# A change to a kernel

A Trainium2 kernel in Tile for eight cores. Each change is traced through the code before it is run; then its result is given, and at the end why.

## The inputs

From the reference program:

~~~python
kernel_name = 'mk_sandwich_d1_jaxref_r4_7fc7d1'
_drawn_inputs = setup_float32
def setup_float32(seed: int=0):
    np.random.seed(seed)
    _w = jnp.asarray
    def _L0_attn_setup():
        import jax, jax.numpy as jnp
        import numpy as np
        B, S, D = (2, 512, 256)
        H = 16
        HD = D // H
        SCALE = HD ** (-0.5)
        key = jax.random.key(0)
        ks = jax.random.split(key, 9)
        init = lambda k, shape: jax.random.normal(k, shape, dtype=jnp.float32) * (1.0 / np.sqrt(shape[-1]))
        return {'x': jax.random.normal(ks[0], (B, S, D), dtype=jnp.float32), 'wq': init(ks[1], (D, D)), 'bq': jnp.zeros((D,), jnp.float32), 'wk': init(ks[2], (D, D)), 'bk': jnp.zeros((D,), jnp.float32), 'wv': init(ks[3], (D, D)), 'bv': jnp.zeros((D,), jnp.float32), 'wo': init(ks[4], (D, D)), 'bo': jnp.zeros((D,), jnp.float32)}
    _L0_attn_in = _L0_attn_setup()
    def _L0_ffn_setup():
        import jax, jax.numpy as jnp
        import numpy as np
        TOP_K = 2
        key = jax.random.key(0)
        ks = jax.random.split(key, 6)
        B, S, D, E = (8, 1024, 256, 8)
        s = 1.0 / np.sqrt(D)
        return {'x': jax.random.normal(ks[0], (B, S, D), dtype=jnp.float32), 'Wr': jax.random.normal(ks[1], (D, E), dtype=jnp.float32) * s, 'br': jnp.zeros((E,), dtype=jnp.float32), 'W1': jax.random.normal(ks[2], (E, D, D), dtype=jnp.float32) * s, 'b1': jnp.zeros((E, D), dtype=jnp.float32), 'W2': jax.random.normal(ks[3], (E, D, D), dtype=jnp.float32) * s, 'b2': jnp.zeros((E, D), dtype=jnp.float32)}
    _L0_ffn_in = _L0_ffn_setup()
    _d = {'L0_attn_x': _L0_attn_in['x'], 'L0_attn_wq': _L0_attn_in['wq'], 'L0_attn_bq': _L0_attn_in['bq'], 'L0_attn_wk': _L0_attn_in['wk'], 'L0_attn_bk': _L0_attn_in['bk'], 'L0_attn_wv': _L0_attn_in['wv'], 'L0_attn_bv': _L0_attn_in['bv'], 'L0_attn_wo': _L0_attn_in['wo'], 'L0_attn_bo': _L0_attn_in['bo'], 'L0_ffn_Wr': _L0_ffn_in['Wr'], 'L0_ffn_br': _L0_ffn_in['br'], 'L0_ffn_W1': _L0_ffn_in['W1'], 'L0_ffn_b1': _L0_ffn_in['b1'], 'L0_ffn_W2': _L0_ffn_in['W2'], 'L0_ffn_b2': _L0_ffn_in['b2']}
    _x0 = _d['L0_attn_x']
    _d['L0_attn_x'] = jax.random.normal(jax.random.fold_in(jax.random.key(0), 1), (4, 2048, 256), dtype=_x0.dtype)
    del _x0
    return _d
def setup_float32(seed=0):
    import zlib
    import numpy as np
    out = dict(_drawn_inputs(seed))
    spreads = {'L0_attn_bq': (0.0, 0.1),
     'L0_attn_bk': (0.0, 0.1),
     'L0_attn_bv': (0.0, 0.1),
     'L0_attn_bo': (0.0, 0.1),
     'L0_ffn_br': (0.0, 0.1),
     'L0_ffn_b1': (0.0, 0.1),
     'L0_ffn_b2': (0.0, 0.1)}
    factors = {}
    for name, (base, spread) in spreads.items():
        noise = np.random.default_rng([zlib.crc32(name.encode()), seed]).standard_normal(out[name].shape)
        drawn = base * np.exp(spread * noise) if base else spread * noise
        out[name] = jnp.asarray(drawn.astype(out[name].dtype))
    for name, factor in factors.items():
        out[name] = (out[name] * factor).astype(out[name].dtype)
    return out
def setup_inputs():
    return {k: jnp.asarray(v).astype(jnp.bfloat16) for k, v in setup_float32(0).items()}
~~~

## The kernel

This version passes the check below.

~~~python
import contextlib
from collections import deque
import ml_dtypes
import numpy as np
import concourse.bass as bass
import concourse.tile as tile
from concourse import mybir
from concourse.masks import make_identity
BF = mybir.dt.bfloat16
F32 = mybir.dt.float32
U32 = mybir.dt.uint32
ACTF = mybir.ActivationFunctionType
ALU = mybir.AluOpType
PSUM = bass.MemoryType.PSUM
ENG = mybir.EngineType
D = 256
H = 16
NU = 8
EPS = 1e-5
SBANKS = 3
SEGMENTS = [[0], [1, 2, 3, 4], [5, 6, 7]]
PHASES = [[0, 1, 2, 3, 4, 5], [6], [7]]
SENDS = [[0, 1, 2, 3, 4, 5], [6, 7]]
BIG = 3.0e38
def input_shard_spec():
    return {"L0_attn_x": (("core_a", "core_b"), None, None)}
def score_tiles():
    tiles, rot = [], 0
    for seg in SEGMENTS:
        streams = []
        for r in range(4):
            pieces = []
            for u in seg:
                for g in range(4):
                    pieces.append((u, 2 * u, 4 * g + r, 128, 0))
                for g in range(4):
                    pieces.append((u, 2 * u + 1, 4 * g + r, 64, 64))
                for j in range(2 * u):
                    for g in range(4):
                        pieces.append((u, j, 4 * g + r, 128, 0))
            banks, cur, used = [], [], 0
            for pc in pieces:
                if used + pc[3] > 512:
                    banks.append(cur)
                    cur, used = [], 0
                cur.append((used, pc))
                used += pc[3]
            banks.append(cur)
            streams.append(banks)
        order = []
        for i in range(max(len(s) for s in streams)):
            for r in range(4):
                if i < len(streams[r]):
                    order.append((r, streams[r][i]))
        tiles += [order[i : i + SBANKS] for i in range(0, len(order), SBANKS)]
    return tiles
def kernel(tc, ins, outs):
    nc = tc.nc
    out = outs[0]
    xs = ins["L0_attn_x"][0]
    with contextlib.ExitStack() as st:
        const = st.enter_context(tc.tile_pool(name="const", bufs=1))
        work = st.enter_context(tc.tile_pool(name="work", bufs=3))
        ppool = st.enter_context(tc.tile_pool(name="ppool", bufs=6))
        ps_s = st.enter_context(tc.tile_pool(name="ps_s", bufs=2, space=PSUM))
        ps_o = st.enter_context(tc.tile_pool(name="ps_o", bufs=1, space=PSUM))
        ps_m = st.enter_context(tc.tile_pool(name="ps_m", bufs=1, space=PSUM))
        st.enter_context(tc.manual_schedule(engines={ENG.PE, ENG.Activation, ENG.DVE, ENG.Pool}))
        xw = [const.tile([128, 2, D], BF, name=f"xw{i}") for i in range(8)]
        def load_x(i):
            src = xs[256 * i : 256 * i + 256, :]
            nc.sync.dma_start(out=xw[i][:], in_=src.rearrange("(j q) d -> q j d", q=128))
        wraw = {nm: const.tile([128, 2, D], BF, name=nm) for nm in ("wq", "wk", "wv", "wo")}
        def load_w(eng, nm):
            eng.dma_start(out=wraw[nm][:], in_=ins[f"L0_attn_{nm}"].rearrange("(k p) n -> p k n", p=128))
        braw = const.tile([1, 2, D], BF, name="braw")
        bv_bc = const.tile([128, D], BF, name="bv_bc")
        bo_bc = const.tile([128, D], BF, name="bo_bc")
        xown = const.tile([128, NU, D], BF, name="xown")
        x0row = const.tile([1, D], BF, name="x0row")
        wr_b = const.tile([128, 2, 8], BF, name="wr_b")
        br_b = const.tile([1, 8], BF, name="br_b")
        maskc = const.tile([128, 64], BF, name="maskc")
        load_w(nc.scalar, "wk")
        load_x(0)
        load_w(nc.sync, "wq")
        nc.gpsimd.dma_start(out=braw[:, 0, :], in_=ins["L0_attn_bq"][None, :])
        nc.gpsimd.dma_start(out=braw[:, 1, :], in_=ins["L0_attn_bk"][None, :])
        load_x(1)
        load_w(nc.sync, "wv")
        nc.sync.dma_start(out=bv_bc[:], in_=ins["L0_attn_bv"][None, :].to_broadcast([128, D]))
        k_ = np.arange(128)[:, None]
        q_ = np.arange(64)[None, :]
        mtab = np.stack([np.where(k_ <= q_, BIG, 0.0), np.where(k_ - 64 <= q_, BIG, 0.0)])
        mtab = nc.inline_tensor(mtab.astype(ml_dtypes.bfloat16), name="mtab")
        p_pe = nc.tensor.partition_id() % 2
        p_sp = nc.sync.partition_id() % 2
        nc.sync.dma_start(out=maskc[:], in_=mtab[bass.ds(p_sp, 1), :, :].rearrange("a p o -> p (a o)"))
        for i in range(2, 8):
            load_x(i)
        for v in range(2):
            src = xs.rearrange("(u s) d -> s u d", s=256)[bass.ds(p_sp * 64 + 128 * v, 64), :, :]
            nc.sync.dma_start(out=xown[64 * v : 64 * v + 64, :, :], in_=src)
        load_w(nc.sync, "wo")
        nc.sync.dma_start(out=bo_bc[:], in_=ins["L0_attn_bo"][None, :].to_broadcast([128, D]))
        nc.sync.dma_start(out=x0row[:], in_=xs[0:1, :])
        nc.sync.dma_start(out=wr_b[:], in_=ins["L0_ffn_Wr"].rearrange("(k p) n -> p k n", p=128))
        nc.sync.dma_start(out=br_b[:], in_=ins["L0_ffn_br"][None, :])
        one1 = const.tile([1, 1], F32, name="one1")
        nc.vector.memset(one1[:], 1.0)
        actw = const.tile([1, 1], F32, name="actw")
        nc.scalar.activation(actw[:], one1[:], ACTF.Exp)
        zer = const.tile([128, 512], BF, name="zer")
        nc.vector.memset(zer[:], 0.0)
        wpad = {nm: const.tile([128, 2, 4, 4, 32], BF, name=nm + "p") for nm in ("wk", "wq")}
        nc.vector.memset(wpad["wk"][:], 0.0)
        nc.vector.memset(wpad["wq"][:], 0.0)
        brow = const.tile([1, 2, 4, 4, 32], BF, name="brow")
        nc.gpsimd.memset(brow[:], 0.0)
        nc.gpsimd.memset(brow[:, 1, :, :, 16:17], 1.0)
        mhalf = const.tile([128, 8], F32, name="mhalf")
        nc.gpsimd.memset(mhalf[:], -0.5)
        one1b = const.tile([1, 1], BF, name="one1b")
        nc.gpsimd.memset(one1b[:], 1.0)
        ident = const.tile([128, 128], BF, name="ident")
        make_identity(nc, ident[:])
        idle = ps_s.tile([128, SBANKS, 512], F32, name="s_ps", tag="s")
        def dummy(n):
            for i in range(n):
                nc.tensor.matmul(idle[:, 0, :], lhsT=zer[:, 0:128], rhs=zer[:], start=True, stop=True)
        dummy(9)
        for i, nm in ((1, "wk"), (0, "wq")):
            for kd in range(2):
                nc.scalar.copy(
                    wpad[nm][:, kd, :, :, 0:16],
                    wraw[nm][:, kd, :].rearrange("p (g h e) -> p g h e", g=4, h=4),
                )
            nc.scalar.copy(
                brow[:, i, :, :, 0:16], braw[:, i, :].rearrange("o (g h e) -> o g h e", g=4, h=4)
            )
        bqk = const.tile([128, 2, 4], F32, name="bqk")
        def bias_cols():
            bps = ps_m.tile([128, 8], F32, name="bps", tag="m")
            for i in range(2):
                for g in range(4):
                    nc.tensor.matmul(
                        bps[:, i * 4 + g : i * 4 + g + 1],
                        lhsT=brow[:, i, g, :, :].rearrange("o h e -> o (h e)"),
                        rhs=one1b[:],
                        start=True,
                        stop=True,
                    )
            nc.vector.tensor_copy(bqk[:].rearrange("p a g -> p (a g)"), bps[:])
        def rstd_of(mv, n, eps=EPS):
            P = mv.shape[0]
            ve = work.tile([P, n], F32, name="ve", tag=f"ve{P}_{n}")
            rs = work.tile([P, n], F32, name="rs", tag=f"rs{P}_{n}")
            nc.gpsimd.tensor_scalar(ve[:], mv[:, :, 1], eps, None, ALU.add)
            nc.gpsimd.tensor_tensor(rs[:], ve[:], mhalf[0:P, 0:n], ALU.pow)
            return rs
        def stats(src_list):
            P = src_list[0].shape[0]
            n = len(src_list)
            mv = work.tile([P, n, 2], F32, name="mv", tag=f"mv{P}_{n}")
            for i, s in enumerate(src_list):
                bs = work.tile([P, 6], F32, name="bs", tag=f"bs{P}")
                nc.vector.bn_stats(bs[:], s)
                nc.vector.bn_aggr(mv[:, i, :], bs[:])
            return mv
        startup = [True, 0]
        def misc(shape, dt, name):
            startup[1] ^= 1
            if startup[0] and startup[1]:
                return ps_o.tile(shape, dt, name=name, tag="o")
            return ps_m.tile(shape, dt, name=name, tag="m")
        KT = [const.tile([128, 4, 256], BF, name=f"KT{i}") for i in range(8)]
        QT = [const.tile([128, 4, 128], BF, name=f"QT{i}") for i in range(8)]
        VA = [const.tile([128, 2, H, 32], BF, name=f"VA{i}") for i in range(8)]
        def project(i):
            mv = stats([xw[i][:, 0, :], xw[i][:, 1, :]])
            rs = rstd_of(mv, 2)
            yield 2, 0
            xn = work.tile([128, 2, D], BF, name="xn")
            for t in range(2):
                nc.vector.tensor_scalar(
                    xn[:, t, :], xw[i][:, t, :], mv[:, t, 0:1], rs[:, t : t + 1], ALU.subtract, ALU.mult
                )
            nc.gpsimd.memset(VA[i][:, :, :, 16:32], 1.0)
            yield 1, 1.0
            tp = misc([128, 2, 256], BF, "tp")
            for kd in range(2):
                for t in range(2):
                    nc.tensor.transpose(
                        tp[:, kd, t * 128 : t * 128 + 128], xn[:, t, kd * 128 : kd * 128 + 128], ident[:]
                    )
            xT = work.tile([128, 2, 256], BF, name="xT")
            nc.vector.tensor_copy(xT[:], tp[:])
            own = xT[:].rearrange("p k (t v q) -> p k t v q", t=2, v=2)
            yield 1, 1.1
            def k_mm(kp, g):
                for kd in range(2):
                    nc.tensor.matmul(
                        kp,
                        lhsT=wpad["wk"][:, kd, g, :, :].rearrange("p h e -> p (h e)"),
                        rhs=xT[:, kd, :],
                        start=kd == 0,
                        stop=kd == 1,
                    )
            def q_mm(qp):
                for g in range(4):
                    for kd in range(2):
                        nc.tensor.matmul(
                            qp[:, g, :].rearrange("p (t q) -> p t q", t=2),
                            lhsT=wpad["wq"][:, kd, g, :, :].rearrange("p h e -> p (h e)"),
                            rhs=own[:, kd, :, bass.ds(p_pe, 1), :].rearrange("p t a q -> p t (a q)"),
                            start=kd == 0,
                            stop=kd == 1,
                        )
            def k_evac(kp, g0, ng):
                nc.vector.tensor_tensor(
                    KT[i][:, g0 : g0 + ng, :],
                    kp,
                    bqk[:, 1, g0 : g0 + ng].unsqueeze(2).to_broadcast([128, ng, 256]),
                    ALU.add,
                )
            def q_evac(qp):
                nc.vector.tensor_tensor(
                    QT[i][:], qp, bqk[:, 0, :].unsqueeze(2).to_broadcast([128, 4, 128]), ALU.add
                )
            if i == 0:
                s = ps_s.tile([128, SBANKS, 512], F32, name="s_ps", tag="s")
                kp = s[:, 1:3, :].rearrange("p a (b t) -> p (a b) t", b=2)
                for g in (2, 3, 0, 1):
                    k_mm(kp[:, g, :], g)
                qp = s[:, 0, :].rearrange("p (g q) -> p g q", g=4)
                q_mm(qp)
                k_evac(kp[:, 2:4, :], 2, 2)
                for g in range(2):
                    nc.scalar.activation(
                        KT[i][:, g, :], kp[:, g, :], ACTF.Identity, bias=bqk[:, 1, g : g + 1]
                    )
                q_evac(qp)
            else:
                qp = misc([128, 4, 128], F32, "qp")
                q_mm(qp[:])
                q_evac(qp[:])
                for gp in range(2):
                    yield 1, 1.2
                    kp = misc([128, 2, 256], F32, "kp")
                    for g2 in range(2):
                        k_mm(kp[:, g2, :], gp * 2 + g2)
                    k_evac(kp[:], gp * 2, 2)
            yield 1, 1.2
            vp = misc([128, 2, 256], F32, "vp")
            for t in range(2):
                for kd in range(2):
                    nc.tensor.matmul(
                        vp[:, t, :],
                        lhsT=xT[:, kd, t * 128 : t * 128 + 128],
                        rhs=wraw["wv"][:, kd, :],
                        start=kd == 0,
                        stop=kd == 1,
                    )
            nc.vector.tensor_tensor(
                VA[i][:, :, :, 0:16],
                vp[:].rearrange("p t (h e) -> p t h e", h=H),
                bv_bc[:].rearrange("p (h e) -> p h e", h=H).unsqueeze(1).to_broadcast([128, 2, H, 16]),
                ALU.add,
            )
        W1 = [const.tile([128, 2, D], BF, name=f"W1_{k}") for k in range(2)]
        W2 = [const.tile([128, 2, D], BF, name=f"W2_{k}") for k in range(2)]
        b1c = const.tile([128, 2, 2], BF, name="b1c")
        b1f = const.tile([128, 2, 2], F32, name="b1f")
        b2r = const.tile([128, 2, D], BF, name="b2r")
        b2s = const.tile([128, D], F32, name="b2s")
        def cols_of(row):
            ps = ps_m.tile([128, 2], F32, name="colp", tag="m")
            for k in range(2):
                nc.tensor.matmul(
                    ps[:, k : k + 1], lhsT=row[:, k * 128 : k * 128 + 128], rhs=one1[:], start=True, stop=True
                )
            c = work.tile([128, 2], F32, name="colc")
            nc.vector.tensor_copy(c[:], ps[:])
            return c
        def row_times(cols, w, n):
            ps = ps_m.tile([1, n], F32, name="rowp", tag="m")
            for k in range(2):
                nc.tensor.matmul(ps[:], lhsT=cols[:, k : k + 1], rhs=w[:, k, :], start=k == 0, stop=k == 1)
            return ps
        def route():
            wv32 = const.tile([128, 2, D], F32, name="wv32")
            wo32 = const.tile([128, 2, D], F32, name="wo32")
            wr32 = const.tile([128, 2, 8], F32, name="wr32")
            nc.gpsimd.tensor_copy(wv32[:], wraw["wv"][:])
            nc.gpsimd.tensor_copy(wo32[:], wraw["wo"][:])
            nc.gpsimd.tensor_copy(wr32[:], wr_b[:])
            mv = stats([x0row[:]])
            rs = rstd_of(mv, 1)
            yield 2, 0
            xn0 = work.tile([1, D], F32, name="lnrow")
            nc.vector.tensor_scalar(xn0[:], x0row[:], mv[:, 0, 0:1], rs[:, 0:1], ALU.subtract, ALU.mult)
            yield 3, 0.7
            c = cols_of(xn0)
            yield 2, 0.7
            v0 = work.tile([1, D], F32, name="v0")
            nc.vector.tensor_tensor(v0[:], row_times(c, wv32, D)[:], bv_bc[0:1, :], ALU.add)
            yield 2, 0.7
            c = cols_of(v0)
            yield 2, 0.7
            y0 = work.tile([1, D], F32, name="y0")
            nc.vector.tensor_tensor(y0[:], row_times(c, wo32, D)[:], bo_bc[0:1, :], ALU.add)
            yield 1, 0
            mv = stats([y0[:]])
            rs = rstd_of(mv, 1)
            yield 2, 0
            l0 = work.tile([1, D], F32, name="lnrow")
            nc.vector.tensor_scalar(l0[:], y0[:], mv[:, 0, 0:1], rs[:, 0:1], ALU.subtract, ALU.mult)
            x1 = work.tile([1, D], F32, name="x10")
            nc.vector.tensor_tensor(x1[:], l0[:], x0row[:], ALU.add)
            mv = stats([x1[:]])
            rs = rstd_of(mv, 1)
            yield 2, 0
            l1 = work.tile([1, D], F32, name="lnrow")
            nc.vector.tensor_scalar(l1[:], x1[:], mv[:, 0, 0:1], rs[:, 0:1], ALU.subtract, ALU.mult)
            yield 3, 0.7
            c = cols_of(l1)
            yield 2, 0.7
            sc = work.tile([1, 8], F32, name="sc")
            nc.vector.tensor_tensor(sc[:], row_times(c, wr32, 8)[:], br_b[:], ALU.add)
            mx = work.tile([1, 8], F32, name="mx")
            ix = const.tile([1, 8], U32, name="ix")
            nc.vector.max_with_indices(mx[:], ix[:], sc[:])
            for k in range(2):
                e = nc.values_load(ix[0:1, k : k + 1], engines=[ENG.SP], min_val=0, max_val=7)
                nc.sync.dma_start(
                    out=W1[k][:],
                    in_=ins["L0_ffn_W1"][bass.ds(e, 1), :, :].rearrange("a (k p) n -> p (a k) n", p=128),
                )
                nc.sync.dma_start(
                    out=W2[k][:],
                    in_=ins["L0_ffn_W2"][bass.ds(e, 1), :, :].rearrange("a (k p) n -> p (a k) n", p=128),
                )
                nc.sync.dma_start(
                    out=b1c[:, k, :],
                    in_=ins["L0_ffn_b1"][bass.ds(e, 1), :].rearrange("a (k p) -> p (a k)", p=128),
                    allow_slow_non_contiguous=True,
                )
                nc.sync.dma_start(
                    out=b2r[:, k, :], in_=ins["L0_ffn_b2"][bass.ds(e, 1), :].to_broadcast([128, D])
                )
            yield 5, 0
            nc.gpsimd.tensor_copy(b1f[:], b1c[:])
            nc.gpsimd.tensor_tensor(b2s[:], b2r[:, 0, :], b2r[:, 1, :], ALU.add)
        tiles = score_tiles()
        nt = len(tiles)
        onat = [const.tile([128, D], BF, name=f"onat{u}") for u in range(NU)]
        npieces = [sum(1 for tl in tiles for _, b in tl for _, pc in b if pc[0] == u) for u in range(NU)]
        need_pair = [max(pc[0] for _, b in tl for _, pc in b) for tl in tiles]
        def emit_qk(t):
            ps = ps_s.tile([128, SBANKS, 512], F32, name="s_ps", tag="s")
            n = max(len(b) for _, b in tiles[t])
            for s in range(n):
                for bi, (r, bank) in enumerate(tiles[t]):
                    if s < len(bank):
                        off, (u, j, h, w, q0) = bank[s]
                        g = h // 4
                        nc.tensor.matmul(
                            ps[:, bi, off : off + w],
                            lhsT=KT[j // 2][32 * r : 32 * r + 32, g, (j % 2) * 128 : (j % 2) * 128 + 128],
                            rhs=QT[u][32 * r : 32 * r + 32, g, q0 : q0 + w],
                            start=True,
                            stop=True,
                        )
            return ps
        def emit_exp(t, ps):
            pt = ppool.tile([128, SBANKS, 512], BF, name="pt")
            fills = [sum(pc[3] for _, pc in bank) for _, bank in tiles[t]]
            if all(f == fills[0] for f in fills):
                nb, f = len(fills), fills[0]
                nc.scalar.activation(pt[:, 0:nb, 0:f], ps[:, 0:nb, 0:f], ACTF.Exp, scale=0.25)
            else:
                for bi, f in enumerate(fills):
                    nc.scalar.activation(pt[:, bi, 0:f], ps[:, bi, 0:f], ACTF.Exp, scale=0.25)
            return pt
        def emit_mask(t, pt):
            runs = []
            for bi, (r, bank) in enumerate(tiles[t]):
                mine_, i = [], 0
                while i < len(bank):
                    off, (u, j, h, w, q0) = bank[i]
                    n = 1
                    while i + n < len(bank) and bank[i + n][1][3] == w and bank[i + n][1][1] == j:
                        n += 1
                    if j >= 2 * u:
                        mine_.append((off, n, w))
                    i += n
                runs.append(mine_)
            if all(x == runs[0] for x in runs):
                todo = [(0, len(runs), x) for x in runs[0]]
            else:
                todo = [(bi, 1, x) for bi, xs_ in enumerate(runs) for x in xs_]
            for bi, nb, (off, n, w) in todo:
                v = pt[:, bi : bi + nb, off : off + n * w].rearrange("p b (n w) -> p b n w", w=w)[:, :, :, 0:64]
                m = maskc[:].unsqueeze(1).unsqueeze(1).to_broadcast([128, nb, n, 64])
                nc.vector.tensor_tensor(v, v, m, ALU.min)
        oacc = {}
        done = [0] * NU
        avq = deque()
        def emit_av(upto):
            while avq and avq[0][0] <= upto:
                cur = min(e[4][0] for e in avq)
                todo = [e for e in avq if e[0] <= upto and e[4][0] == cur]
                for e in todo:
                    avq.remove(e)
                    t, pt, bi, off, (u, j, h, w, q0) = e
                    if u not in oacc:
                        oacc[u] = ps_o.tile([128, H, 32], F32, name="oacc", tag="o")
                    nc.tensor.matmul(
                        oacc[u][q0 : q0 + w, h, :],
                        lhsT=pt[:, bi, off : off + w],
                        rhs=VA[j // 2][:, j % 2, h, :],
                        start=done[u] == 0,
                        stop=done[u] == npieces[u] - 1,
                        skip_group_check=True,
                    )
                    done[u] += 1
                if done[cur] < npieces[cur]:
                    return None
                return cur
            return None
        def normalise(u):
            rc = work.tile([128, H], F32, name="rc")
            nc.vector.reciprocal(rc[:], oacc[u][:, :, 16])
            nc.vector.tensor_tensor(
                onat[u][:].rearrange("p (h e) -> p h e", h=H),
                oacc[u][:, :, 0:16],
                rc[:].unsqueeze(2).to_broadcast([128, H, 16]),
                ALU.mult,
            )
        x1 = [const.tile([128, D], F32, name=f"x1_{u}") for u in range(NU)]
        phase_of = {u: (i, ph.index(u)) for i, ph in enumerate(PHASES) for u in ph}
        hin = [const.tile([128, 2, 128 * len(ph)], BF, name=f"hin{i}") for i, ph in enumerate(PHASES)]
        def transpose2(src, dst):
            tp = ps_m.tile([128, 2, 128], BF, name="tp2", tag="m")
            for k in range(2):
                nc.tensor.transpose(tp[:, k, :], src[:, k * 128 : k * 128 + 128], ident[:])
            nc.vector.tensor_copy(dst, tp[:])
        def post_attn(u):
            oT = work.tile([128, 2, 128], BF, name="oT")
            transpose2(onat[u], oT[:])
            yield 1, 0.9
            ap = ps_m.tile([128, D], F32, name="ap", tag="m")
            for k in range(2):
                nc.tensor.matmul(ap[:], lhsT=oT[:, k, :], rhs=wraw["wo"][:, k, :], start=k == 0, stop=k == 1)
            z = work.tile([128, D], F32, name="z")
            nc.vector.tensor_tensor(z[:], ap[:], bo_bc[:], ALU.add)
            mv = stats([z[:]])
            rs = rstd_of(mv, 1)
            yield 1, 0
            zn = work.tile([128, D], F32, name="zn")
            nc.vector.tensor_scalar(zn[:], z[:], mv[:, 0, 0:1], rs[:, 0:1], ALU.subtract, ALU.mult)
            nc.vector.tensor_tensor(x1[u][:], zn[:], xown[:, u, :], ALU.add)
            mv2 = stats([x1[u][:]])
            rs2 = rstd_of(mv2, 1)
            yield 1, 0
            xn1 = work.tile([128, D], BF, name="xn1")
            nc.vector.tensor_scalar(xn1[:], x1[u][:], mv2[:, 0, 0:1], rs2[:, 0:1], ALU.subtract, ALU.mult)
            yield 2, 0.8
            i, ui = phase_of[u]
            transpose2(xn1, hin[i][:, :, ui * 128 : ui * 128 + 128])
        every = [const.tile([128, 8, len(ph), D], BF, name=f"ev{i}") for i, ph in enumerate(SENDS)]
        mine = [const.tile([128, len(ph), D], BF, name=f"mine{i}") for i, ph in enumerate(SENDS)]
        send_of = {u: (i, ph.index(u)) for i, ph in enumerate(SENDS) for u in ph}
        hT = [const.tile([128, 4, 128 * len(ph)], BF, name=f"hT{i}") for i, ph in enumerate(PHASES)]
        def ffn_up(i):
            nc.scalar.activation(actw[:], one1[:], ACTF.Gelu)
            n = 128 * len(PHASES[i])
            per = min(4, (SBANKS * 512) // n)
            for m0 in range(0, 4, per):
                s = ps_s.tile([128, SBANKS, 512], F32, name="s_ps", tag="s")
                flat = s[:].rearrange("p a b -> p (a b)")
                for km in range(m0, m0 + per):
                    k, m = km // 2, km % 2
                    c = 0
                    while c < n:
                        pos = (km - m0) * n + c
                        w = min(n - c, 512 - pos % 512)
                        for kd in range(2):
                            nc.tensor.matmul(
                                flat[:, pos : pos + w],
                                lhsT=W1[k][:, kd, m * 128 : m * 128 + 128],
                                rhs=hin[i][:, kd, c : c + w],
                                start=kd == 0,
                                stop=kd == 1,
                            )
                        c += w
                for km in range(m0, m0 + per):
                    k, m = km // 2, km % 2
                    pos = (km - m0) * n
                    nc.scalar.activation(
                        hT[i][:, km, :], flat[:, pos : pos + n], ACTF.Gelu, bias=b1f[:, k, m : m + 1]
                    )
        def ffn_down(i):
            last = i == len(PHASES) - 1
            def apply(z, mv, rs, u):
                si, ui = send_of[u]
                zn = work.tile([128, D], F32, name="zn")
                nc.vector.tensor_scalar(zn[:], z[:], mv[:, 0, 0:1], rs[:, 0:1], ALU.subtract, ALU.mult)
                (nc.vector if last else nc.gpsimd).tensor_tensor(mine[si][:, ui, :], zn[:], x1[u][:], ALU.add)
            prev = None
            for ui, u in enumerate(PHASES[i]):
                fp = ps_m.tile([128, D], F32, name="fp", tag="m")
                for km in range(4):
                    nc.tensor.matmul(
                        fp[:],
                        lhsT=hT[i][:, km, ui * 128 : ui * 128 + 128],
                        rhs=W2[km // 2][:, km % 2, :],
                        start=km == 0,
                        stop=km == 3,
                    )
                z = work.tile([128, D], F32, name="z")
                nc.vector.tensor_tensor(z[:], fp[:], b2s[:], ALU.add)
                if prev:
                    apply(*prev)
                mv = stats([z[:]])
                prev = (z, mv, rstd_of(mv, 1, eps=4 * EPS), u)
                yield 1, (1.0 if ui + 1 < len(PHASES[i]) else 0)
            apply(*prev)
        outv = out.rearrange("b (u v p i) d -> p v i b u d", u=8, v=2, p=2)
        def gather(i):
            ph = SENDS[i]
            u0, nu = ph[0], len(ph)
            with tc.collective(
                replica_groups=[list(range(8))], shared_outs=[every[i][:]], sems=1
            ) as cc:
                (recv,) = cc.sems
                inc = cc.remote_dma_broadcast_einops(
                    every[i][:].rearrange("p r u d -> p r (u d)"),
                    mine[i][:].rearrange("p u d -> p (u d)"),
                    remote_sem=recv,
                    repeat="R p f -> S p R f",
                )
                cc.wait_inc(recv, inc, acquire=[every[i][:]])
            src = every[i][:].rearrange("p (b a) u d -> a p b u d", a=2)
            for v in range(2):
                for a in range(2):
                    o, f = outv[a, v, :, :, u0 : u0 + nu, :], src[a, 64 * v : 64 * v + 64]
                    if nu <= 4:
                        for k in range(nu):
                            (nc.scalar if a else nc.sync).dma_start(out=o[:, :, k, :], in_=f[:, :, k, :])
                    else:
                        for b in range(4):
                            nc.sync.dma_start(out=o[:, b], in_=f[:, b])
        p0, p1 = project(0), project(1)
        next(p0)
        next(p0)
        dummy(1)
        next(p0)
        bias_cols()
        next(p1)
        dummy(2)
        next(p0)
        next(p1)
        next(p1)
        scores, pts = {}, {}
        def issue_exp(t):
            pts[t] = emit_exp(t, scores.pop(t))
            for bi, (r, bank) in enumerate(tiles[t]):
                for off, pc in bank:
                    avq.append((t, pts[t], bi, off, pc))
        scores[0] = emit_qk(0)
        issue_exp(0)
        for _ in p0:
            pass
        LAG = 3
        misc_free = [0.0]
        class Side:
            def __init__(self, task, at, cost, prio, kind):
                self.task, self.at, self.cost, self.prio, self.kind = task, at, cost, prio, kind
                self.steps = 0
            def step(self, t):
                self.steps += 1
                if self.cost:
                    misc_free[0] = max(misc_free[0], t) + self.cost
                try:
                    gap, self.cost = next(self.task)
                    self.at = t + gap
                    return True
                except StopIteration:
                    return False
        side = [Side(project(i), 0 if i == 2 else 1, 0, 0.1 * i, ("pair", i)) for i in range(2, 8)]
        side.insert(0, Side(p1, 0, 1.1, 0, ("pair", 1)))
        side[0].steps = 3
        side.append(Side(route(), 20, 0, 3, ("route",)))
        phase_done = {i: 0 for i in range(len(PHASES))}
        up_next = 0
        sends_done = {i: 0 for i in range(len(SENDS))}
        def finished(e, t):
            side.remove(e)
            if e.kind[0] == "post":
                phase_done[phase_of[e.kind[1]][0]] += 1
            elif e.kind[0] == "down":
                for u in PHASES[e.kind[1]]:
                    si = send_of[u][0]
                    sends_done[si] += 1
                    if sends_done[si] == len(SENDS[si]):
                        gather(si)
        def force(pair, steps, t):
            for e in list(side):
                if e.kind[0] == "pair" and e.kind[1] <= pair:
                    while e.steps < steps:
                        if not e.step(t):
                            finished(e, t)
                            break
        t, ended = 0, None
        while t < nt or avq or side or ended is not None:
            if 1 <= t <= nt:
                emit_mask(t - 1, pts[t - 1])
            if t + 1 < nt:
                force(need_pair[t + 1], 6, t)
                scores[t + 1] = emit_qk(t + 1)
            if t == LAG:
                startup[0] = False
            if 0 <= t - LAG < nt:
                force(need_pair[t - LAG], 99, t)
            if ended is not None:
                normalise(ended)
                side.append(Side(post_attn(ended), max(t + 1, 38), 0.8, 2 if ended < 7 else 1, ("post", ended)))
            ended = emit_av(t - LAG if t < nt else nt)
            if ended is not None and t >= nt:
                normalise(ended)
                side.append(Side(post_attn(ended), t, 0.8, 1, ("post", ended)))
                ended = None
            active = [e for e in side if e.kind[0] == "pair"][:2] + [e for e in side if e.kind[0] != "pair"]
            ran_misc = False
            for e in sorted(active, key=lambda e: (e.cost == 0, e.prio)):
                if e.at > t:
                    continue
                if e.cost and (ran_misc or misc_free[0] > t + 0.3):
                    continue
                ran_misc = ran_misc or e.cost > 0
                if not e.step(t):
                    finished(e, t)
            if t + 1 < nt:
                issue_exp(t + 1)
            if up_next < len(PHASES) and phase_done[up_next] == len(PHASES[up_next]):
                if not any(e.kind[0] == "route" for e in side) and (up_next == 0 or t >= nt + 1):
                    ffn_up(up_next)
                    side.append(Side(ffn_down(up_next), t + 1, 1.0, 1, ("down", up_next)))
                    up_next += 1
            t += 1
~~~

## The check

Each version is built for the chip and then run in the instruction-level simulator with its race detector on. The run must end, and the outputs must be finite and agree with the reference within bounds. A version can fail by a data race, a semaphore race, a deadlock, NaN or inf, wrong values, a read of memory that it has not written, or a refusal by the build. The simulator fills memory that was never written with NaN and refuses most reads of bytes that still belong to an earlier tile. Tile gives a tile its slot at its first write; tiles of one tag take their slots in the order in which the code first writes them, while other ready work may be reordered; a deadlock over slots is found when the kernel is built. The race detector takes semaphore waits and drains, with what follows from them, as order. Queue order serves between TensorE's matmuls and transposes, except in the row-tile case below; on another engine it does not order a compute instruction's write after an earlier compute instruction's read, whatever the distance. It also counts as data races, when nothing orders them, two engines on one PSUM bank and 32-partition quadrant, reads included; two matmuls from different row tiles of one tiling mode into one bank and quadrant; and two Pool instructions in which different Q7 cores both read or both write the same 16 partitions, the cores being counted from each operand's start partition. A wait on an engine's compute instruction covers its earlier compute instructions. Most reads of SBUF or PSUM bytes last written under another tensor's name are refused, padding included.

## Change 1, to the kernel above

~~~diff
--- before.py
+++ after.py
@@ -61,6 +61,7 @@
     with contextlib.ExitStack() as st:
         const = st.enter_context(tc.tile_pool(name="const", bufs=1))
         work = st.enter_context(tc.tile_pool(name="work", bufs=3))
+        small = st.enter_context(tc.tile_pool(name="small", bufs=10))
         ppool = st.enter_context(tc.tile_pool(name="ppool", bufs=6))
         ps_s = st.enter_context(tc.tile_pool(name="ps_s", bufs=2, space=PSUM))
         ps_o = st.enter_context(tc.tile_pool(name="ps_o", bufs=1, space=PSUM))
@@ -140,7 +141,7 @@
             )
         bqk = const.tile([128, 2, 4], F32, name="bqk")
         def bias_cols():
-            bps = ps_m.tile([128, 8], F32, name="bps", tag="m")
+            bps = ps_o.tile([128, 8], F32, name="bps", tag="o")
             for i in range(2):
                 for g in range(4):
                     nc.tensor.matmul(
@@ -153,27 +154,27 @@
             nc.vector.tensor_copy(bqk[:].rearrange("p a g -> p (a g)"), bps[:])
         def rstd_of(mv, n, eps=EPS):
             P = mv.shape[0]
-            ve = work.tile([P, n], F32, name="ve", tag=f"ve{P}_{n}")
-            rs = work.tile([P, n], F32, name="rs", tag=f"rs{P}_{n}")
+            ve = small.tile([P, n], F32, name="ve", tag=f"ve{P}_{n}")
+            rs = small.tile([P, n], F32, name="rs", tag=f"rs{P}_{n}")
             nc.gpsimd.tensor_scalar(ve[:], mv[:, :, 1], eps, None, ALU.add)
             nc.gpsimd.tensor_tensor(rs[:], ve[:], mhalf[0:P, 0:n], ALU.pow)
             return rs
         def stats(src_list):
             P = src_list[0].shape[0]
             n = len(src_list)
-            mv = work.tile([P, n, 2], F32, name="mv", tag=f"mv{P}_{n}")
+            mv = small.tile([P, n, 2], F32, name="mv", tag=f"mv{P}_{n}")
             for i, s in enumerate(src_list):
-                bs = work.tile([P, 6], F32, name="bs", tag=f"bs{P}")
+                bs = small.tile([P, 6], F32, name="bs", tag=f"bs{P}")
                 nc.vector.bn_stats(bs[:], s)
                 nc.vector.bn_aggr(mv[:, i, :], bs[:])
             return mv
         startup = [True, 0]
         def misc(shape, dt, name):
             startup[1] ^= 1
-            if startup[0] and startup[1]:
+            if startup[0] and not startup[1]:
                 return ps_o.tile(shape, dt, name=name, tag="o")
             return ps_m.tile(shape, dt, name=name, tag="m")
-        KT = [const.tile([128, 4, 256], BF, name=f"KT{i}") for i in range(8)]
+        KT = [[const.tile([128, 2, 256], BF, name=f"KT{i}_{a}") for a in range(2)] for i in range(8)]
         QT = [const.tile([128, 4, 128], BF, name=f"QT{i}") for i in range(8)]
         VA = [const.tile([128, 2, H, 32], BF, name=f"VA{i}") for i in range(8)]
         def project(i):
@@ -187,14 +188,20 @@
                 )
             nc.gpsimd.memset(VA[i][:, :, :, 16:32], 1.0)
             yield 1, 1.0
-            tp = misc([128, 2, 256], BF, "tp")
+            if i == 0:
+                tp = ps_s.tile([128, 2, 256], BF, name="tp0", tag="s")
+            else:
+                tp = misc([128, 2, 256], BF, "tp")
             for kd in range(2):
                 for t in range(2):
                     nc.tensor.transpose(
                         tp[:, kd, t * 128 : t * 128 + 128], xn[:, t, kd * 128 : kd * 128 + 128], ident[:]
                     )
             xT = work.tile([128, 2, 256], BF, name="xT")
-            nc.vector.tensor_copy(xT[:], tp[:])
+            if i == 1:
+                nc.scalar.copy(xT[:], tp[:])
+            else:
+                nc.vector.tensor_copy(xT[:], tp[:])
             own = xT[:].rearrange("p k (t v q) -> p k t v q", t=2, v=2)
             yield 1, 1.1
             def k_mm(kp, g):
@@ -216,11 +223,11 @@
                             start=kd == 0,
                             stop=kd == 1,
                         )
-            def k_evac(kp, g0, ng):
+            def k_evac(kp, gp):
                 nc.vector.tensor_tensor(
-                    KT[i][:, g0 : g0 + ng, :],
+                    KT[i][gp][:],
                     kp,
-                    bqk[:, 1, g0 : g0 + ng].unsqueeze(2).to_broadcast([128, ng, 256]),
+                    bqk[:, 1, 2 * gp : 2 * gp + 2].unsqueeze(2).to_broadcast([128, 2, 256]),
                     ALU.add,
                 )
             def q_evac(qp):
@@ -228,18 +235,23 @@
                     QT[i][:], qp, bqk[:, 0, :].unsqueeze(2).to_broadcast([128, 4, 128]), ALU.add
                 )
             if i == 0:
-                s = ps_s.tile([128, SBANKS, 512], F32, name="s_ps", tag="s")
-                kp = s[:, 1:3, :].rearrange("p a (b t) -> p (a b) t", b=2)
-                for g in (2, 3, 0, 1):
-                    k_mm(kp[:, g, :], g)
-                qp = s[:, 0, :].rearrange("p (g q) -> p g q", g=4)
+                s1 = ps_s.tile([128, SBANKS, 512], F32, name="s_ps", tag="s")
+                kp = s1[:, 0, :].rearrange("p (b t) -> p b t", b=2)
+                k_mm(kp[:, 0, :], 2)
+                k_mm(kp[:, 1, :], 3)
+                k_evac(kp, 1)
+                qp = ps_o.tile([128, 4, 128], F32, name="qp", tag="o")
                 q_mm(qp)
-                k_evac(kp[:, 2:4, :], 2, 2)
+                q_evac(qp)
+                s2 = ps_s.tile([128, SBANKS, 512], F32, name="s_ps", tag="s")
                 for g in range(2):
+                    k_mm(s2[:, 0, 256 * g : 256 * g + 256], g)
                     nc.scalar.activation(
-                        KT[i][:, g, :], kp[:, g, :], ACTF.Identity, bias=bqk[:, 1, g : g + 1]
-                    )
-                q_evac(qp)
+                        KT[i][0][:, g, :],
+                        s2[:, 0, 256 * g : 256 * g + 256],
+                        ACTF.Identity,
+                        bias=bqk[:, 1, g : g + 1],
+                    )
             else:
                 qp = misc([128, 4, 128], F32, "qp")
                 q_mm(qp[:])
@@ -249,7 +261,7 @@
                     kp = misc([128, 2, 256], F32, "kp")
                     for g2 in range(2):
                         k_mm(kp[:, g2, :], gp * 2 + g2)
-                    k_evac(kp[:], gp * 2, 2)
+                    k_evac(kp[:], gp)
             yield 1, 1.2
             vp = misc([128, 2, 256], F32, "vp")
             for t in range(2):
@@ -366,7 +378,7 @@
                         g = h // 4
                         nc.tensor.matmul(
                             ps[:, bi, off : off + w],
-                            lhsT=KT[j // 2][32 * r : 32 * r + 32, g, (j % 2) * 128 : (j % 2) * 128 + 128],
+                            lhsT=KT[j // 2][g // 2][32 * r : 32 * r + 32, g % 2, (j % 2) * 128 : (j % 2) * 128 + 128],
                             rhs=QT[u][32 * r : 32 * r + 32, g, q0 : q0 + w],
                             start=True,
                             stop=True,
@@ -410,6 +422,7 @@
             while avq and avq[0][0] <= upto:
                 cur = min(e[4][0] for e in avq)
                 todo = [e for e in avq if e[0] <= upto and e[4][0] == cur]
+                todo.sort(key=lambda e: -e[4][3])
                 for e in todo:
                     avq.remove(e)
                     t, pt, bi, off, (u, j, h, w, q0) = e
@@ -553,14 +566,14 @@
                             nc.sync.dma_start(out=o[:, b], in_=f[:, b])
         p0, p1 = project(0), project(1)
         next(p0)
+        next(p1)
         next(p0)
-        dummy(1)
-        next(p0)
-        bias_cols()
         next(p1)
         dummy(2)
         next(p0)
         next(p1)
+        bias_cols()
+        next(p0)
         next(p1)
         scores, pts = {}, {}
         def issue_exp(t):
@@ -570,8 +583,8 @@
                     avq.append((t, pts[t], bi, off, pc))
         scores[0] = emit_qk(0)
         issue_exp(0)
-        for _ in p0:
-            pass
+        next(p1)
+        next(p1)
         LAG = 3
         misc_free = [0.0]
         class Side:
@@ -589,8 +602,9 @@
                 except StopIteration:
                     return False
         side = [Side(project(i), 0 if i == 2 else 1, 0, 0.1 * i, ("pair", i)) for i in range(2, 8)]
-        side.insert(0, Side(p1, 0, 1.1, 0, ("pair", 1)))
-        side[0].steps = 3
+        side.insert(0, Side(p0, 0, 1.2, 0, ("pair", 0)))
+        side.insert(1, Side(p1, 0, 1.2, 0, ("pair", 1)))
+        side[0].steps = side[1].steps = 6
         side.append(Side(route(), 20, 0, 3, ("route",)))
         phase_done = {i: 0 for i in range(len(PHASES))}
         up_next = 0
@@ -612,6 +626,7 @@
                         if not e.step(t):
                             finished(e, t)
                             break
+                    misc_free[0] = min(misc_free[0], t + 1)
         t, ended = 0, None
         while t < nt or avq or side or ended is not None:
             if 1 <= t <= nt:
@@ -631,14 +646,14 @@
                 normalise(ended)
                 side.append(Side(post_attn(ended), t, 0.8, 1, ("post", ended)))
                 ended = None
-            active = [e for e in side if e.kind[0] == "pair"][:2] + [e for e in side if e.kind[0] != "pair"]
-            ran_misc = False
+            active = [e for e in side if e.kind[0] == "pair"][: 4 if t < LAG else 2] + [e for e in side if e.kind[0] != "pair"]
+            ran_misc = 0
             for e in sorted(active, key=lambda e: (e.cost == 0, e.prio)):
                 if e.at > t:
                     continue
-                if e.cost and (ran_misc or misc_free[0] > t + 0.3):
+                if e.cost and (ran_misc >= 2 if t < LAG else ran_misc or misc_free[0] > t + 0.3):
                     continue
-                ran_misc = ran_misc or e.cost > 0
+                ran_misc += e.cost > 0
                 if not e.step(t):
                     finished(e, t)
             if t + 1 < nt:
~~~

### Trace

1. Hunks in order.
 - Pool `small`, bufs=10, is added in SBUF.
 - `bps` moves from tag m to tag o.
 - `ve`, `rs`, `mv`, `bs` move to `small`.
 - `misc` flips its parity.
 - `KT[i]` becomes two tiles of [128, 2, 256].
 - For pair 0, `tp` becomes `tp0` under tag s. For pair 1, the `xT` copy moves to ScalarE.
 - `k_evac` takes `gp`. The pair-0 branch uses `s1`, a tag-o `qp`, and `s2`.
 - The `emit_qk` index changes, and `emit_av` sorts by width.
 - The prologue order changes, p0's V step moves into the loop, and `steps` becomes 6 for both.
 - `force` clamps `misc_free`, and the side loop admits four pairs and two misc steps while t < LAG.

2. Space in `small`: the largest tile is `bs`, 24 bytes. About eleven tags of ten slots, even at 32 bytes each, add about 3.5 KiB, while `work` gives up a little. The large consts (`every` 32 KiB, `KT` 16, `VA` 16, and the rest) come nowhere near the 208 KiB the Trainium skill gives as usable. PSUM stays at 6 + 1 + 1 banks, and `tp0` is 1024 bytes inside a three-bank slot.

3. Prologue order by hand.
 - p0 step 1 (stats), p1 step 1, p0 step 2 (xn), p1 step 2, `dummy(2)`.
 - p0 step 3 (`tp0`, xT), p1 step 3 (`tp`, xT), `bias_cols`.
 - p0 step 4 (the whole i == 0 branch, up to the yield before `vp`), p1 step 4 (`qp`).
 - `emit_qk(0)`, exp 0, then p1 steps 5 and 6 (both `kp`).

4. Tag s has two slots. First writes come as `idle`, `tp0`, `s1`, `s2`, scores 0, scores 1. Does `idle` outlive its slot? Its last writer is `dummy(2)`, before `tp0`; `dummy(1)` is gone and nothing calls `dummy` later. So `s1` takes the slot of `idle`. `s2` takes that of `tp0`, whose only reader is the DVE copy into `xT`, issued earlier. Scores 0 needs the `k_evac(kp, 1)` read of `s1`, also earlier. No slot request waits on something later in the order.

5. Tags o and m. `misc` toggles before testing, so p1's `tp` gets 1 and goes to m, `qp` gets 0 and goes to o, the two `kp` go to m and o, p0's `vp` to m, p1's `vp` to o. Tag o therefore sees `bps`, p0 `qp`, p1 `qp`, p1 `kp`, p1 `vp`, then `oacc[0]` at t=3. Each is read by a DVE instruction emitted before the next is written: `tensor_copy(bqk…, bps[:])`, `q_evac`, `q_evac`, `k_evac`, the VA add. `startup[0] = False` falls at t == LAG before `emit_av(0)`, so no misc tile lands on top of `oacc`. One slot suffices.

6. Is `bqk` written before its first read? `bias_cols()` precedes p0's fourth `next`, which holds the first `k_evac`. It also precedes `q_evac` and the Identity activations. Yes.

7. Bank conflict in `s2`: `k_mm` for g=0 writes columns 0:256 of bank 0, ScalarE reads them, then g=1 writes columns 256:512 of the same bank. The PE write of g=1 could collide with the ScalarE read of g=0. These are accesses to one tensor and one bank by two engines, and Tile serializes such a pair with a semaphore. The g=1 `first_mm` clears bits, not data, so g=0 would stay intact anyway. In `s1` both groups finish before DVE reads, and each group closes its two `kd` matmuls before the next starts.

8. ScalarE copy of p1's `tp`: a bf16 PSUM read into SBUF is legal. ScalarE reaches it after the weight copies and waits for p1's transposes, which sit before anything on PE that needs ScalarE's later work. No cycle appears.

9. Operands of the i == 0 branch. `k_evac(kp, 1)` adds a [128, 2, 256] view and a broadcast of `bqk[:, 1, 2:4]`, matching g=2 and 3 written by `k_mm`. `q_mm(qp)` slices `qp`. `q_evac(qp)` now passes the tile itself, where the other branch writes `qp[:]`. Whether the builder takes an unsliced tile as an operand is not settled by any printed line, and the Trainium skill does not say. This stays a residual build risk.

10. `KT` index: `KT[j // 2][g // 2][…, g % 2, …]`. g=3 reads half 1, row 1, written from `kp[:, 1, :]` by `k_mm(…, 3)`. For pairs ≥ 1, `gp * 2 + g2` fills half `gp`. Tile 0 uses all g with j=0, and all of `KT[0]` and `QT[0]` is written by then.

11. Step counts: p1 truly ran six. p0 ran four, but its branch has no yields for qp/kp, so calling it 6 leaves exactly the `vp` step. `force(…, 6)` skips it rightly and `force(…, 99)` at t=3 would finish it.

12. Early trips of the loop.
 - t=0: active is p0 to p3. p0 runs `vp` and ends, p1 runs `vp` and ends (`ran_misc` = 2), p2 does stats (`at` = 2), and p3 has `at` = 1.
 - t=1: p3, p4, p5 do stats, so four `mv`/`rs` pairs are live. Three slots would be short; `small` has ten.
 - t=2: p2 writes xn. `emit_qk(3)` needs pair 1, which is ready.
 - t=3: `emit_av(0)` reads `VA[0]`, written at t=0. p2 transposes and p3 writes xn.

13. Could `xT` or `xn` (three slots each in `work`) jam? p0 and p1 release `xT` at t=0, before p2 writes its own at t=3. From t=3 on only two pairs are active, so at most two live, and `force` goes pair by pair. Tile 7 first needs pair 2, tile 15 pair 3, tile 24 pair 4, so forced steps come after earlier pairs are done.

14. The sort in `emit_av`: does the first matmul of each u still clear all quadrants? The zero region in the Trainium skill's PSUM page is the bank times the quadrants written. Width 128 now comes first, so `start=done[u] == 0` covers 0–127. A 64-wide piece later sets bits of partitions 64–127 in its head's columns only, and a following 128-wide piece overwrites the upper half and adds in the lower, which is right. `avq.remove(e)` meets the same `pt` by identity within one t, so the right entry goes.

15. Middle and end. The post tasks from t=38 hold one `oT`, `z` and `zn` each, across one yield, with one misc step per t, so three slots hold. For t ≥ LAG the conditional is `ran_misc or misc_free[0] > t + 0.3`, with a count in place of a flag and the same truth. The clamp only makes a step eligible earlier. At t ≥ 93 `ended` is handled as before, and gathers are untouched.

16. Weighing: no slot cycle, unordered pair or unwritten read was found. The riskiest new access is the `s2` bank shared by PE and ScalarE, closed by Tile's same-bank serialization within a tensor around the `nc.scalar.activation(KT[i][0][:, g, :], …)` line. The remaining doubt is the bare `qp` operand at build. The forecast is a pass.

Verdict before the run: it passes the check (chance of passing: 82 in 100).

### Result

The version passed the check.

## Why change 1 passed

A near version deadlocked:

~~~text
concourse.bass_interp.DeadlockException: Deadlock detected!
Tile mv_453 (needed by I-456, InstBNStatsAggregate from kernel.py::168) is waiting for a slot of tag 'mv128_2' of pool 'work' (bufs=3); all of that tag's slots are held by mv_406, mv_431, mv_442.
If the tiles on a line above must be live at the same time, raise bufs= for their tag or give some of them another tag.
Core 0, ins I-458, InstBNStats from kernel.py::167 deadlocked waiting for instruction I-456, InstBNStatsAggregate from kernel.py::168 to start in instruction I-458
[cut]
~~~

From that version to this one:

~~~diff
--- before.py
+++ after.py
@@ -62,4 +62,5 @@
         const = st.enter_context(tc.tile_pool(name="const", bufs=1))
         work = st.enter_context(tc.tile_pool(name="work", bufs=3))
+        small = st.enter_context(tc.tile_pool(name="small", bufs=10))
         ppool = st.enter_context(tc.tile_pool(name="ppool", bufs=6))
         ps_s = st.enter_context(tc.tile_pool(name="ps_s", bufs=2, space=PSUM))
@@ -154,6 +155,6 @@
         def rstd_of(mv, n, eps=EPS):
             P = mv.shape[0]
-            ve = work.tile([P, n], F32, name="ve", tag=f"ve{P}_{n}")
-            rs = work.tile([P, n], F32, name="rs", tag=f"rs{P}_{n}")
+            ve = small.tile([P, n], F32, name="ve", tag=f"ve{P}_{n}")
+            rs = small.tile([P, n], F32, name="rs", tag=f"rs{P}_{n}")
             nc.gpsimd.tensor_scalar(ve[:], mv[:, :, 1], eps, None, ALU.add)
             nc.gpsimd.tensor_tensor(rs[:], ve[:], mhalf[0:P, 0:n], ALU.pow)
@@ -162,7 +163,7 @@
             P = src_list[0].shape[0]
             n = len(src_list)
-            mv = work.tile([P, n, 2], F32, name="mv", tag=f"mv{P}_{n}")
+            mv = small.tile([P, n, 2], F32, name="mv", tag=f"mv{P}_{n}")
             for i, s in enumerate(src_list):
-                bs = work.tile([P, 6], F32, name="bs", tag=f"bs{P}")
+                bs = small.tile([P, 6], F32, name="bs", tag=f"bs{P}")
                 nc.vector.bn_stats(bs[:], s)
                 nc.vector.bn_aggr(mv[:, i, :], bs[:])
~~~

The easiest place to break is the wider early admission, `[: 4 if t < LAG else 2]`. At t=0 pairs 0 and 1 end and pair 2 takes its statistics. At t=1 the active pairs are 2 to 5, and pairs 3, 4 and 5 take theirs. Pair 2 resumes only at t=2, since `yield 2, 0` follows `rs = rstd_of(mv, 2)`. Its `mv` is last read by the `xn` `tensor_scalar`, which DVE, under `manual_schedule`, gets after pair 5's statistics. Four `mv` tiles of one tag are therefore wanted at once.

The near version kept `mv` in `work`, bufs=3. Its message says that mv_453 waits for a slot of 'mv128_2' held by mv_406, mv_431 and mv_442. Likely these holders belong to pairs 2, 3 and 4 and the waiter to pair 5; the message does not name pairs. I-458 is stuck behind I-456. The rule, from the code, is that a slot comes free only after its tile's last access, read or write, and here that access is a read queued behind the waiter.

`mv = small.tile(...)` with bufs=10 covers the four. `rs` is live over the same span and moves too; `rs` alone at three slots was not run. The kernel before the change admits only two pairs per trip, which kept it within three slots.

On a chip. No chip run of this version is shown, and a pass in the simulator leaves that open.

The trace in hindsight. The forecast was right. Step 12 decided it: it counts four live `mv`/`rs` pairs at t=1, says three slots fall short, and sets ten against them, which is what the near version's message shows. Step 16 nevertheless names the `s2` bank, not these slots, as the riskiest access.

Step 14 is false in "overwrites the upper half and adds in the lower": a 64-wide piece sets the bits on partitions 64–127, and its head's j = 2u piece, 128 wide and earlier, has already set them on all 128, so a following 128-wide piece adds in both halves. The sums are right that way. Step 15 is also wrong to count `zn` among the tiles held across a yield: `post_attn` writes and last reads it within one step, and of its `work` tiles only `oT`, `z` and `xn1` cross one; nothing turned on it.

Step 9 left open whether `q_evac(qp)` may take an unsliced tile; the pass settles that the build accepts it.

To carry over. When a software pipeline admits more tasks before an earlier one resumes, count for each pool tag the tiles live across the yield, trip by trip, against `bufs`, with the engine's fixed order deciding when each is released.
